# A change to a kernel

A Trainium2 kernel in raw Bass. Each change is traced through the code before it is run; then its result is given, and at the end why.

## The inputs

The reference program's inputs, by name, type and shape:

~~~text
x: float32 [16, 256, 256]
ctx_1024: float32 [16, 120, 256]
g_xattn: float32 [1]
g_ffn: float32 [1]
L0_xattn_pe: float32 [512, 64]
L0_xattn_W_in: float32 [256, 256]
L0_xattn_b_in: float32 [256]
L0_xattn_g_ln: float32 [256]
L0_xattn_beta_ln: float32 [256]
L0_xattn_Wp1: float32 [64, 320]
L0_xattn_bp1: float32 [320]
L0_xattn_Wp2: float32 [320, 256]
L0_xattn_bp2: float32 [256]
L0_xattn_a: float32 [1]
L0_xattn_g1: float32 [256]
L0_xattn_be1: float32 [256]
L0_xattn_W1a: float32 [256, 512]
L0_xattn_b1a: float32 [512]
L0_xattn_W1b: float32 [512, 256]
L0_xattn_b1b: float32 [256]
L0_xattn_g2: float32 [256]
L0_xattn_be2: float32 [256]
L0_xattn_W2a: float32 [256, 512]
L0_xattn_b2a: float32 [512]
L0_xattn_W2b: float32 [512, 256]
L0_xattn_b2b: float32 [256]
L0_ffn_Wm: float32 [256, 256]
L0_ffn_bm: float32 [256]
L0_ffn_expert_emb: float32 [32, 16]
L0_ffn_W1: float32 [16, 32, 128]
L0_ffn_b1: float32 [16, 128]
L0_ffn_W2: float32 [16, 128, 32]
L0_ffn_b2: float32 [16, 32]
L0_ffn_Wo: float32 [256, 256]
L0_ffn_bo: float32 [256]
~~~

## The kernel

This version passes the check below. Parts that the changes do not touch are left out, as marked.

~~~python
from contextlib import ExitStack
import numpy as np
import concourse.bass as bass
from concourse import mybir
ALU = mybir.AluOpType
ACT = mybir.ActivationFunctionType
AX = mybir.AxisListType
F32 = mybir.dt.float32
F16 = mybir.dt.float16
NB = 8
NC = 32
CH = 8
L = 316
K1 = 30
W = 256 + K1
SL = CH // 2 * W
TR = 7
SC = 64.0
EPS = 1e-5
BIG = -1e30
NH = 3
N = 256
C_G1, C_BE1, C_B1A, C_G2, C_BE2, C_B2A = 0, 2, 4, 8, 10, 12
C_BP1, C_BP2, C_A, C_GX, C_GF, C_B2 = 16, 19, 21, 22, 23, 24
C_N = 40
# ... lines 26 to 32 stand in the diff
WT_AT = {32 * b - 7: b for b in range(1, NB)}
LG_AT, EXP_AT = {8: 5, 12: 6, 24: 7}, 26
ROUTE0 = {4: range(0, 4), 5: range(4, 5), 6: range(5, 10), 7: range(10, 14)}
HEADS6, NORM7, TURN7, HEADS7 = 1, (2, 3, 4, 5), 6, 9
KP = 24
def turn2(b):
    return norm2(b)
def turn3(b):
    return norm3(b)
def norm2(b):
    return 8 + b if b < 2 else 6 + 2 * b
def norm3(b):
    return 11 + 2 * b if b < 6 else 16 + b
def chunks(s):
    return range(UPTO.get(s - 1, 0), UPTO.get(s, 0))
def turn_ahead(c):
    return c // 8 + 5 if c % 8 == 6 and c < NC - 8 else None
def last(c):
    return c % 8 == 7
def transposer_uses():
    out = [("conv", 0, 0), ("conv", 0, 1)]
    out += [("turn", turn2(s), k) for s in range(3) for k in range(2)]
    for s in range(2, NB):
        out += [("turn", turn3(s - 2), k) for k in range(2)]
        out += [("head", s - 2, g) for g in range(2)]
        if s + 1 < NB:
            out += [("turn", turn2(s + 1), k) for k in range(2)]
    out += [("turn", 22, 0), ("turn", 22, 1), ("wt", 0, 0), ("head", 6, 0), ("head", 6, 1),
            ("turn", 23, 0), ("turn", 23, 1), ("head", 7, 0), ("head", 7, 1)]
    return out
def output_uses():
    out = []
    for n in range(N + 1):
        if n in WT_AT:
            out.append(("wt", WT_AT[n]))
        if n in LG_AT:
            out.append(("lg", LG_AT[n]))
        if n >= 1:
            out.append(("down", n - 1))
        if n >= 32 and n % 32 in FIN:
            out.append(("fin", 4 * (n // 32 - 1) + FIN.index(n % 32)))
    return out
def flamingo_kernel(nc, xd, ctxT, peT, wp1, wp2, win, w1a, w1b, w2a, w2b, wm, wo,
                    ew1, ew2, eb, cols, rows, ident, ramp, tvec, ones, out):
    with ExitStack() as ctx:
        def sb(name, cols_, dt=F32):
            return ctx.enter_context(nc.sbuf_tensor(name, [128, cols_], dt))
        def sem(name):
            return ctx.enter_context(nc.semaphore(name))
        XR = sb("XR", 8192)
        DC = sb("DC", 8192)
        RA = sb("RA", 16384)
        WK = sb("WK", 11264)
        W1 = {h: sb("W1" + h, 2048, F16) for h in "hl"}
        W2 = {h: sb("W2" + h, 2048, F16) for h in "hl"}
        WM = {h: sb("WM" + h, 512, F16) for h in "hl"}
        WO = {h: sb("WO" + h, 512, F16) for h in "hl"}
        EB = {h: sb("EB" + h, 64, F16) for h in "hl"}
        EW1 = sb("EW1", 2048, F16)
        EW2 = sb("EW2", 512)
        CV = sb("CV", C_N)
        BR = sb("BR", 768, F16)
        RB = sb("RB", 256)
        ON = sb("ON", 512, F16)
# ... lines 97 to 114 left out
        Z = RA[:, 8192:12288].bitcast(F16).rearrange("p (s j l b) -> p s j l b", s=2, j=128, l=2)
        ZS = RA[:, 12288:14336].bitcast(F16).rearrange("p (j x) -> p j x", j=128)
# ... lines 117 to 125 left out
        S = {h: WK[:, 6144 + 1024 * j:6144 + 1024 * j + 1024].bitcast(F16) for j, h in enumerate("hl")}
# ... lines 127 to 185 left out
        s_zx = [sem(f"s_zx{u}") for u in range(4)]
# ... lines 187 to 190 left out
        p_conv, p_flip, p_head, p_lg, p_wt, p_be = (sem("p_" + n) for n in ("conv", "flip", "head", "lg", "wt", "be"))
        p_up, p_down, p_fin = (sem("p_" + n) for n in ("up", "down", "fin"))
        a_tanh, a_w1h, a_hid, a_ea, a_wnd, a_br = (sem("a_" + n) for n in ("tanh", "w1h", "hid", "ea", "wnd", "br"))
        a_zh, a_w2h, a_wm, a_wo, a_eb, a_ew = (sem("a_" + n) for n in ("zh", "w2h", "wm", "wo", "eb", "ew"))
# ... lines 195 to 199 left out
        v_zl, v_dc, v_rc, v_rho = (sem("v_" + n) for n in ("zl", "dc", "rc", "rho"))
        v_rv, v_w2l, v_wm, v_wo, v_eb, v_ew = (sem("v_" + n) for n in ("rv", "w2l", "wm", "wo", "eb", "ew"))
        v_st, v_ag, v_ep, v_nm, v_nb, v_lo, v_sg, v_be = (sem("v_" + n) for n in ("st", "ag", "ep", "nm", "nb", "lo", "sg", "be"))
# ... lines 203 to 221 left out
        def x_place(b):
            at = (0, 1, 0, 2, 1, 0, 1, 0)
            return (XS + [XR[:, 2048:3072]])[at[b]], l_x[0][at[b]], 16 * at[:b + 1].count(at[b])
        def heads_high(b, g):
            return (a_hh, 2 * b + g + 1) if b < 6 else (v_hh, 2 * (b - 6) + g + 1)
        def gated(b):
            return (v_gate, b + 1) if b < 3 else (g_gate, b - 2)
        def summed(n):
            b, g, e = iteration(n)
            return (g_ac, 15 * (n // 16) + e) if e else (v_mul, n + 1)
        def ew_mixed():
            return v_ew, 2
        def sync_program(sp):
            def load_x(key, b):
                where, there, _ = x_place(b) if key == 0 else (XS[b % 2], l_x[1][b % 2], 0)
                sp.dma_start(where.rearrange("p (t n) -> p t n", t=4),
                             xd[512 * b:512 * b + 512, :].rearrange("(t p) n -> p t n", p=128)).then_inc(there, 16)
            def load_T(c):
                if c < TR:
                    sp.wait_ge(s_wp, 64)
                else:
                    sp.wait_ge(p_conv, c - TR + 1)
                for r in range(2):
                    for a in range(2):
                        p0 = 64 * r + K1 * a
                        src = bass.AP(tensor=wpd, offset=(256 * a + 128 * r + 4 * c) * 2 * L, ap=[[1, K1], [L, CH], [1, W]])
                        sp.dma_start(slot(c)[p0:p0 + K1, :, :, :].rearrange("p q i n -> p (q i) n"), src).then_inc(l_T[c % TR], 16)
            def by_part(w):
                return w.rearrange("(k p) n -> p k n", p=128)
            sp.dma_start(RA[0:64, 0:512], peT).then_inc(l_h, 16)
            sp.dma_start(RA[0:64, 512:832], wp1).then_inc(l_h, 16)
            sp.dma_start(CV[:, :], cols).then_inc(l_cv, 16)
            load_x(0, 0)
            sp.dma_start(RA[:, 832:1344], by_part(wp2[0:256, :])).then_inc(l_h2, 16)
            sp.dma_start(RA[0:64, 1344:1600], wp2[256:320, :]).then_inc(l_h2, 16)
            sp.dma_start(RA[:, 1600:2112], tvec).then_inc(l_h2, 16)
            sp.dma_start(DC[:, 0:4096], ctxT).then_inc(l_z, 16)
            sp.dma_start(XR[:, 7168:8192], by_part(win)).then_inc(l_z, 16)
            sp.dma_start(RZ[:, :], rows[:, 0:768]).then_inc(l_z, 16)
            sp.dma_start(RVS, rows[0:33, 768:1536]).then_inc(l_rv, 16)
            sp.dma_start(XR[:, 0:1024], by_part(w1a)).then_inc(l_w1a, 16)
            sp.dma_start(ID[:, :], ident).then_inc(l_id, 16)
            load_x(0, 1)
            sp.dma_start(XR[:, 1024:2048], by_part(w1b)).then_inc(l_w1, 16)
            for i, h in enumerate("hl"):
                sp.wait_ge(v_whs, i + 1)
                for a in range(2):
                    sp.dma_start(wpd.ap()[a, :, i, :].rearrange("(k p) n -> p k n", k=2),
                                 whs[h][:, :, a, :]).then_inc(s_wp, 16)
            load_x(0, 3)
            sp.wait_ge(v_nm, 1)
            load_x(0, 2)
            for c in range(TR):
                load_T(c)
            sp.wait_ge(v_nm, 2)
            load_x(0, 4)
            sp.dma_start(WMS, by_part(wm)).then_inc(l_w2, 16)
            sp.dma_start(WOS, by_part(wo)).then_inc(l_w2, 16)
            sp.dma_start(XR[:, 4096:5120], by_part(w2a)).then_inc(l_w2, 16)
            sp.dma_start(XR[:, 5120:6144], by_part(w2b)).then_inc(l_w2, 16)
            sp.wait_ge(p_ctx, 4)
            sp.dma_start(XR[0:98, 6144:8192], ew1).then_inc(l_w2, 16)
            sp.dma_start(EBF, eb).then_inc(l_w2, 16)
            sp.dma_start(RB[:, :], rows[:, 1536:1792]).then_inc(l_bo, 16)
# ... lines 286 to 303 stand in the diff
                        load_x(1, b)
            sp.wait_ge(p_conv, NC)
            sp.wait_ge(v_out, NB)
            sp.dma_start(TS[96:98, :, :], ones.rearrange("p (h n) -> p h n", h=8)).then_inc(l_one, 16)
            sp.wait_ge(p_flip, NC)
            sp.dma_start(EW2[:, :], ew2).then_inc(l_w3, 16)
            sp.dma_start(RMP[:, :], ramp).then_inc(l_w3, 16)
            def spread_heads(b):
                ht = heads_of(b)
                sp.wait_ge(v_hl, 2 * b + 2)
                for q in range(4):
                    sp.dma_start(TS[64:96, q:8:4, 512 * b:512 * b + 512],
                                 ht["l"][32 * q:32 * q + 32, :].rearrange("p (g n) -> p g n", g=2)).then_inc(s_tl[b], 16)
                sp.wait_ge(*heads_high(b, 1))
                for q in range(4):
                    for r in range(2):
                        sp.dma_start(TS[32 * r:32 * r + 32, q:8:4, 512 * b:512 * b + 512],
                                     ht["h"][32 * q:32 * q + 32, :].rearrange("p (g n) -> p g n", g=2)).then_inc(s_ts[b], 16)
            for s in range(NB):
                if s >= 1 and s + 1 < NB:
                    sp.wait_ge(v_out, 8 + s)
                    load_x(1, s + 1)
                if s >= 2:
                    spread_heads(s - 2)
            def keep_weights(b):
                sp.wait_ge(v_wt, b + 1)
                sp.dma_start(wtd.ap()[b, :, :], weighed(b)).then_inc(s_wt[b], 16)
            def spread_weights(m):
                b, g, e = iteration(2 * m)
                if m >= 4:
                    sp.wait_ge(v_mul, 2 * m - 6)
                if e == 0 and g == 0:
                    sp.wait_ge(s_wt[b], 16)
                for q in range(4):
                    src = bass.AP(tensor=wtd, offset=(128 * b + 32 * q + 16 * g + e) * 512, ap=[[0, 32], [512, 2], [1, 512]])
                    sp.dma_start(WB[m % 4][32 * q:32 * q + 32, :].rearrange("p (e n) -> p e n", e=2), src).then_inc(l_wb[m % 4], 16)
            def store(b, u):
                sp.wait_ge(v_fin, 4 * b + 2 * u + 2)
                r0 = 512 * b + 256 * u
                sp.dma_start(out[r0:r0 + 256, :].rearrange("(t p) n -> p t n", p=128),
                             OB[u].rearrange("p (t n) -> p t n", t=2)).then_inc(s_out[u], 16)
            keep_weights(0)
            for m in range(4):
                if m == 2:
                    sp.wait_ge(p_l2, 16)
                spread_weights(m)
            spread_heads(6)
            for n in range(0, N, 2):
                if n // 2 + 4 < N // 2:
                    spread_weights(n // 2 + 4)
                if n == 12:
                    spread_heads(7)
                if n % 32 == 22 and n // 32 + 1 < NB:
                    keep_weights(n // 32 + 1)
                if n >= 32 and n % 32 in (12, 30):
                    store(n // 32 - 1, n % 32 // 30)
            for u in range(2):
                store(NB - 1, u)
            for u in range(2):
                sp.wait_ge(s_out[u], 16 * NB)
        def tensor_program(pe):
            def take_pt(*use):
                i = pt_at[use]
                if i >= 2:
# ... lines 368 to 422 left out
            def layer1(j, t, w):
                pe.wait_ge(v_lo, 2 * t + 2)
                xt = XT[t % 2]
                for n in range(4):
                    pa = PA[:, 512 * n:512 * n + 512]
                    if j == 3 and n == 2:
                        pe.wait_ge(v_be, 2)
                    if j and (n > 1 or j >= NB):
                        pe.wait_ge(a_silu, 4 * (j - 1) + n + 1)
                    if 5 <= j < NB and n == 0:
                        pe.wait_ge(a_co, UPTO[j - (j < 7)])
                    for i, (k, (a, b)) in enumerate((k, ab) for k in range(2) for ab in THREE):
                        m = pe.matmul(pa, w[a][:, 512 * k + 128 * n:512 * k + 128 * n + 128], xt[b][:, 512 * k:512 * k + 512],
                                      start=(i == 0), stop=(i == 5))
                    m.then_inc(p_l1, 1)
# ... lines 438 to 453 left out
            def conv(c, s):
# ... lines 455 to 464 left out
                if c % 8 == 0:
                    pe.wait_ge(v_zl, c // 8 + 1)
                    pe.wait_ge(s_zx[c // 8], 32)
                for x, (i, k2, m) in enumerate(((0, 0, 32), (1, 0, 16), (1, 1, 16), (0, 1, 32))):
                    for r in range(2):
                        p0, p1 = 64 * r, 64 * r + 2 * K1
                        for q in range(4):
                            j = 4 * c + q
                            z = Z[p0:p1, 0, j, :, :].rearrange("p l b -> p (l b)") if r == k2 else ZS[p0:p1, j, :]
                            a = pe.matmul(CS[c % 2][32 * q:32 * q + m, r, :], z[:, 0:m],
                                          t[p0:p1, q, i, K1 * k2:K1 * k2 + 256], start=(x == 0), stop=(x == 3))
# ... lines 476 to 504 left out
            def first_turn(t):
                pe.wait_ge(v_nm, t + 1)
# ... lines 507 to 538 left out
            pe.wait_ge(v_nm, 1)
# ... lines 540 to 548 left out
            layer1(0, 0, W1)
            for s in range(1, NB + 1):
# ... lines 551 to 568 left out
                if s < NB:
                    layer1(s, s, W1)
                if s < 7:
                    convs(s)
            for s in range(NB):
# ... lines 574 to 582 left out
                layer1(8 + s, turn2(s), W2)
# ... lines 584 to 594 left out
            def up(k):
# ... lines 596 to 599 left out
                elif k >= 2:
# ... lines 601 to 681 left out
        def vector_program(ve):
# ... lines 683 to 698 left out
            def layer1_bias(u, p):
                b = CV[:, (C_B1A, C_B2A)[u]:(C_B1A, C_B2A)[u] + 4]
# ... lines 701 to 731 left out
            def first_norm(b):
                o = 160 + 48 * (b % 3)
                mv, rs = SM[:, o + 24:o + 32], SM[:, o + 32:o + 40]
                x, there, count = x_place(b)
                ve.wait_ge(there, count)
                norm_stats(b, x)
                norm_aggr(b)
                ve.wait_ge(v_ag, b + 1)
                ve.tensor_scalar(rs[:, 0:4], mv[:, 1:8:2], EPS, None, ALU.add)
                ve.tensor_scalar(rs[:, 4:8], mv[:, 1:8:2], 1.0 + EPS, EPS * EPS, ALU.mult, ALU.add).then_inc(v_ep, 1)
            def normed_twice(b):
                o = 160 + 48 * (b % 3)
                ve.wait_ge(g_pow, b + 1)
                if b == 2:
                    ve.wait_ge(g_br, 1)
                apply(x_place(b)[0], XN0[b % 3], SM[:, o + 24:o + 32], SM[:, o + 36:o + 40], v_nm)
            def once_over_twice(b):
                o = 160 + 48 * (b % 3)
                ve.reciprocal(SM[:, o + 40:o + 44], SM[:, o + 36:o + 40]).then_inc(v_rc, 1)
                ve.wait_ge(v_rc, b + 1)
                ve.scalar_tensor_tensor(out=SM[:, o + 40:o + 44], in0=SM[:, o + 40:o + 44], scalar=SC,
                                        in1=SM[:, o + 32:o + 36], op0=ALU.mult, op1=ALU.mult).then_inc(v_rho, 1)
# ... lines 754 to 770 left out
                for g in range(2):
                    ve.wait_ge(p_head, 2 * b + g + 1)
                    ve.tensor_scalar(ht["h"][:, 512 * g:512 * g + 512], pt("head", b, g), 1.0 / SC, None,
                                     ALU.mult).then_inc(v_hh, 1)
            def last_norm(t):
                sm, mv, rs = place(norm3(7))
                if t == 0:
                    ve.wait_ge(g_pow, norm3(7) + 1)
                c0 = 1024 * 7 + 256 * t
                a = ve.tensor_scalar(WSP[:, c0:c0 + 256], XR[:, c0:c0 + 256], mv[:, 2 * t:2 * t + 1], rs[:, t:t + 1],
                                     ALU.subtract, ALU.mult)
                if t == 3:
                    a.then_inc(v_n3, 1)
            def heads_lo(b):
                ht = heads_of(b)
                for g in range(2):
                    ve.wait_ge(*heads_high(b, g))
                    ve.scalar_tensor_tensor(out=ht["l"][:, 512 * g:512 * g + 512], in0=pt("head", b, g), scalar=1.0 / SC,
                                            in1=ht["h"][:, 512 * g:512 * g + 512], op0=ALU.mult,
                                            op1=ALU.subtract).then_inc(v_hl, 1)
            def taps(d):
                ve.wait_ge(p_tap, d + 1)
                if d == 0:
                    ve.wait_ge(a_wnd, 1)
                    ve.wait_ge(g_zero, 1)
                for a in range(2):
                    m = ve.scalar_tensor_tensor(
                        out=whf[:, d, a, 59 + a:315 + a], in0=PB[:, 512 * d + a:512 * d + 512:2],
                        scalar=CV[:, C_BP2 + d:C_BP2 + d + 1], in1=wnd[:, a:512:2], op0=ALU.add, op1=ALU.mult)
                m.then_inc(v_tap, 1)
            def context(p):
                q0 = 2 * (p % 2)
                ve.wait_ge(p_ctx, p + 1)
                ve.tensor_tensor(
                    zf[:, 1024 * p:1024 * p + 1024].rearrange("p (b n) -> p b n", b=4),
                    PA[:, 512 * q0:512 * q0 + 1024].rearrange("p (b n) -> p b n", b=4),
                    row(R_BIN).unsqueeze(1).broadcast_to([128, 4, 256]), ALU.add).then_inc(v_ctx, 1)
            def context_stats(p):
                ve.wait_ge(v_ctx, p + 1)
                for b in range(4):
                    bb = 4 * p + b
                    a = ve.bn_stats(zst[:, 6 * bb:6 * bb + 6], zf[:, 256 * bb:256 * bb + 256])
                a.then_inc(v_zst, 1)
            def context_part(i0, i1):
                for i in range(i0, i1):
                    bb = i % 16
                    x = zf[:, 256 * bb:256 * bb + 256]
                    if i == 16:
                        ve.wait_ge(v_zg, 1)
                        ve.wait_ge(g_zpow, 1)
                    if i < 16:
                        a = ve.scalar_tensor_tensor(out=x, in0=x, scalar=zmv[:, 2 * bb:2 * bb + 1], in1=row(R_GLN),
                                                    op0=ALU.subtract, op1=ALU.mult)
                    else:
                        a = ve.scalar_tensor_tensor(
                            out=zn4[:, :, :, bb].rearrange("p s j -> p j s"), in0=x.rearrange("p (j s) -> p j s", s=2),
                            scalar=zr[:, bb:bb + 1], in1=row(R_BLN).rearrange("p (j s) -> p j s", s=2),
                            op0=ALU.mult, op1=ALU.add)
                    if bb == 15:
                        a.then_inc(v_zg if i < 16 else v_zb, 1)
            def context_lo(u):
                j0, j1 = 32 * u, 32 * u + 32
                ve.wait_ge(a_zh, u + 1)
                ve.tensor_tensor(Z[:, :, j0:j1, 1, :], zn4[:, :, j0:j1, :], Z[:, :, j0:j1, 0, :], ALU.subtract).then_inc(v_zl, 1)
# ... lines 835 to 840 stand in the diff
                ve.wait_ge(v_rho, b + 1)
                if b in (0, 1):
                    ve.wait_ge(v_w1l, 3)
                    ve.wait_ge(p_be, 1)
                elif b in (4, 5):
                    ve.wait_ge(v_w2l, 3)
                    ve.wait_ge(p_be, 2)
                elif b in (6, 7):
                    ve.wait_ge(a_ew, 2)
                    ve.wait_ge(v_eb, 1)
                o = 160 + 48 * (b % 3) + 40
                for t in range(4):
                    a = ve.scalar_tensor_tensor(out=XR[:, 1024 * b + 256 * t:1024 * b + 256 * t + 256],
                                                in0=XN0[b % 3][:, 256 * t:256 * t + 256], scalar=SM[:, o + t:o + t + 1],
                                                in1=PB[:, 256 * t:256 * t + 256], op0=ALU.mult, op1=ALU.add)
                a.then_inc(v_out, 1)
            def gate(b):
                xr = XR[:, 1024 * b:1024 * b + 1024]
                ve.wait_ge(v_out, b + 1)
                ve.wait_ge(v_dc, NC)
                ve.tensor_tensor(xr, xr, DC[:, 1024 * b:1024 * b + 1024], ALU.mult).then_inc(v_gate, 1)
            def second_sum(b):
                xs = XS[b % 2]
                ve.wait_ge(l_x[1][b % 2], 16 * (b // 2 + 1))
                ve.scalar_tensor_tensor(out=xs, in0=XR[:, 1024 * b:1024 * b + 1024], scalar=GXS, in1=xs,
                                        op0=ALU.mult, op1=ALU.add).then_inc(v_sum, 1)
            def second_out(b):
                ve.wait_ge(p_l2, 9 + b)
                ve.wait_ge(v_sum, b + 1)
                ve.scalar_tensor_tensor(out=XR[:, 1024 * b:1024 * b + 1024], in0=PB[:, :], scalar=GXS, in1=XS[b % 2],
                                        op0=ALU.mult, op1=ALU.add).then_inc(v_out, 1)
            def g16(ap):
                return ap.rearrange("p (a e) -> p a e", e=16)
            def b16(ap):
                return ap.unsqueeze(2).broadcast_to([128, 32, 16])
            def less_max(b, p):
                ve.wait_ge(p_lg, b + 1)
                ve.tensor_reduce(rm0, g16(p), AX.X, ALU.max).then_inc(v_max, 1)
                ve.wait_ge(v_max, b + 1)
                ve.wait_ge(s_tl[b], 64)
                ve.tensor_tensor(g16(ranked(b)), g16(p), b16(rm0), ALU.subtract).then_inc(v_rd, 1)
            def route(b, i):
                v, RD, RX = 14 * b, ranked(b), weighed(b)
                if i == 0:
                    ve.wait_ge(v_rd, b + 1)
                    if b:
                        ve.wait_ge(v_rt, v)
                    else:
                        ve.wait_ge(l_w3, 32)
                    m = ve.scalar_tensor_tensor(out=RQ, in0=RD, scalar=0.0, in1=RMP[:, :], op0=ALU.is_equal, op1=ALU.mult)
                elif i == 1:
                    ve.wait_ge(v_rt, v + 1)
                    m = ve.tensor_reduce(rm2, g16(RQ), AX.X, ALU.max)
                elif i == 2:
                    ve.wait_ge(v_rt, v + 2)
                    m = ve.tensor_tensor(g16(RF), g16(RQ), b16(rm2), ALU.is_equal)
                elif i == 3:
                    ve.wait_ge(v_rt, v + 3)
                    m = ve.scalar_tensor_tensor(out=RQ, in0=RF, scalar=BIG, in1=RD, op0=ALU.mult, op1=ALU.add)
                elif i == 4:
                    ve.wait_ge(v_rt, v + 4)
                    m = ve.tensor_reduce(rm, g16(RQ), AX.X, ALU.max)
                elif i == 5:
                    ve.wait_ge(a_exp, b + 1)
                    m = ve.tensor_reduce(rs_, g16(RX), AX.X, ALU.add)
                elif i == 6:
                    ve.wait_ge(v_rt, v + 5)
                    m = ve.tensor_tensor(g16(RQ), g16(RQ), b16(rm), ALU.is_equal)
                elif i == 7:
                    ve.wait_ge(v_rt, v + 6)
                    m = ve.reciprocal(rr, rs_)
                elif i == 8:
                    ve.wait_ge(v_rt, v + 7)
                    m = ve.tensor_tensor(RQ, RQ, RMP[:, :], ALU.mult)
                elif i == 9:
                    ve.wait_ge(v_rt, v + 8)
                    m = ve.tensor_tensor(g16(RX), g16(RX), b16(rr), ALU.mult)
                elif i == 10:
                    ve.wait_ge(v_rt, v + 9)
                    m = ve.tensor_reduce(rm2, g16(RQ), AX.X, ALU.max)
                elif i == 11:
                    ve.wait_ge(v_rt, v + 11)
                    m = ve.tensor_tensor(g16(RQ), g16(RQ), b16(rm2), ALU.is_equal)
                elif i == 12:
                    ve.wait_ge(v_rt, v + 12)
                    m = ve.tensor_tensor(RF, RF, RQ, ALU.add)
                else:
                    ve.wait_ge(v_rt, v + 13)
                    if b:
                        ve.wait_ge(p_wt, b)
                    m = ve.tensor_tensor(WH, RX, RF, ALU.mult)
                m.then_inc(v_rt, 1)
            ve.wait_ge(l_cv, 16)
            ve.tensor_scalar(SM[:, 8:10], CV[:, C_G1:C_G1 + 2], SC, None, ALU.mult)
            ve.tensor_scalar(SM[:, 10:12], CV[:, C_G2:C_G2 + 2], SC, None, ALU.mult).then_inc(v_sg, 1)
            ve.wait_ge(a_tanh, 1)
            ve.tensor_scalar(SM[:, 4:6], SM[:, 2:4], 1.0 / SC, None, ALU.mult).then_inc(v_gs, 1)
            first_norm(0)
            ve.wait_ge(a_ea, 1)
            ve.tensor_scalar(SM[:, 1:2], SM[:, 0:1], -1.0, None, ALU.mult).then_inc(v_ea, 1)
            normed_twice(0)
            taps(0)
            taps(1)
            ve.wait_ge(v_tap, 2)
            ve.tensor_scalar(whs["h"], whf, SC, None, ALU.mult).then_inc(v_whs, 1)
            ve.wait_ge(v_whs, 1)
            split_lo(whf, whs["h"], whs["l"], v_whs)
            context(0)
            context_stats(0)
            ve.wait_ge(l_rv, 16)
            ve.tensor_scalar(RVS, RVS, SC, None, ALU.mult).then_inc(v_rv, 1)
            turn_lo(0)
            once_over_twice(0)
            context(1)
            ve.wait_ge(v_sg, 1)
            for k in range(2):
                c0, c1 = 512 * k, 512 * k + 512
                ve.wait_ge(a_w1h, k + 1)
                split_lo(XR[:, c0:c1], W1["h"][:, c0:c1], W1["l"][:, c0:c1], v_w1l, G1S[k])
            context(2)
            first_norm(1)
            context(3)
            layer1_bias(0, PT[:, 0:4])
            ve.wait_ge(a_w1h, 3)
            split_lo(XR[:, 1024:2048], W1["h"][:, 1024:2048], W1["l"][:, 1024:2048], v_w1l)
            normed_twice(1)
            once_over_twice(1)
            for p in range(1, 4):
                context_stats(p)
            turn_lo(1)
            first_norm(2)
            ve.wait_ge(v_zst, 4)
            for bb in range(16):
                a = ve.bn_aggr(zmv[:, 2 * bb:2 * bb + 2], zst[:, 6 * bb:6 * bb + 6])
            a.then_inc(v_zag, 1)
            ve.wait_ge(v_zag, 1)
            ve.tensor_scalar(zr, zmv[:, 1:32:2], EPS, None, ALU.add).then_inc(v_zep, 1)
            first_out(0)
            normed_twice(2)
            once_over_twice(2)
            first_norm(3)
            for s in range(2, NB):
                if s < 5:
                    turn_lo(s)
                if s == 3:
# ... lines 986 to 992 stand in the diff
                    context_part(*CTX[s][1])
                if s == 5:
                    ve.wait_ge(a_wm, 1)
                    split_lo(WMS, WM["h"][:, :], WM["l"][:, :], v_wm)
                    ve.wait_ge(a_wo, 1)
                    split_lo(WOS, WO["h"][:, :], WO["l"][:, :], v_wo)
                    for i, (c0, c1, scale) in enumerate(((0, 512, G2S[0]), (512, 1024, G2S[1]), (1024, 2048, SC))):
                        ve.wait_ge(a_w2h, i + 1)
                        split_lo(XR[:, 4096 + c0:4096 + c1], W2["h"][:, c0:c1], W2["l"][:, c0:c1], v_w2l, scale)
                if s == 6:
# ... lines 1003 to 1018 stand in the diff
                    ve.wait_ge(a_ew, 1)
                    p0, p1 = ((32, 64), (96, 98))[s - 5]
                    split_lo(XR[p0:p1, 6144:8192], EW1[p0:p1, :], EW1[p0:p1, :], v_ew)
            gate(0)
            gated_stats(0)
            norm_shift(norm2(0))
            gate(1)
            gated_stats(1)
            turn_lo(turn2(0))
            norm_shift(norm2(1))
            first_out(7)
            gate(2)
            for s in range(NB):
                if s >= 1:
                    turn_lo(turn2(s))
                    if s + 1 < NB:
                        gated_stats(s + 1)
                        norm_shift(norm2(s + 1))
                for i in ROUTE0.get(s, ()):
                    route(0, i)
                if s >= 1:
                    second_out(s - 1)
                if s >= 2:
                    turn_lo(turn3(s - 2))
                if s >= 1:
                    third_stats(s - 1)
                second_sum(s)
                if s >= 2:
                    heads_lo(s - 2)
                if s >= 1:
                    norm_shift(norm3(s - 1))
                if s >= 3:
                    less_max(s - 3, PB[:, 0:512])
            def down(n):
                b, g, e = iteration(n)
                dst = PR[n % 3] if e else AC[g]
                ve.wait_ge(p_down, n + 1)
                if n % 2 == 0:
                    ve.wait_ge(l_wb[n // 2 % 4], 64 * (n // 8 + 1))
                if e == 0 and b:
                    ve.wait_ge(g_cm, 2 * (b - 1) + g + 1)
                elif e and n > 3:
                    m = n - 3 if (n - 3) % 16 else n - 4
                    ve.wait_ge(*summed(m))
                ve.scalar_tensor_tensor(out=dst, in0=po("down", n), scalar=col(C_B2 + e),
                                        in1=WB[n // 2 % 4][:, 512 * (n % 2):512 * (n % 2) + 512],
                                        op0=ALU.add, op1=ALU.mult).then_inc(v_mul, 1)
                if n == N - 1:
                    ve.wait_ge(v_mul, N)
                    ve.wait_ge(*summed(n - 1))
                    ve.tensor_tensor(AC[g], AC[g], dst, ALU.add).then_inc(v_mul, 1)
                    ve.wait_ge(v_mul, N + 1)
                    ve.tensor_copy(combined(b, g)["h"], AC[g]).then_inc(v_cm, 1)
                    ve.wait_ge(v_cm, 2 * NB)
                    ve.tensor_tensor(combined(b, g)["l"], AC[g], combined(b, g)["h"], ALU.subtract).then_inc(v_cl, 1)
                elif e == 15:
                    ve.wait_ge(*summed(n))
                    if b + g > 1:
                        ve.wait_ge(p_fin, 4 * (b + g - 1))
                    ve.tensor_copy(combined(b, g)["h"][:, :], AC[g]).then_inc(v_cm, 1)
            def weights(b, bank):
                ve.wait_ge(p_wt, b + 1)
                ve.tensor_copy(weighed(b), bank).then_inc(v_wt, 1)
# ... lines 1082 to 1119 left out
        def scalar_program(ac):
# ... lines 1121 to 1131 left out
            def layer1(j, bcol, tiles=range(4)):
                for n in tiles:
                    pa = PA[:, 512 * n:512 * n + 512]
                    ac.wait_ge(p_l1, 4 * j + n + 1)
                    if j and n == 0:
                        ac.wait_ge(p_l2, j)
                    ac.activation(S["h"][:, 512 * n:512 * n + 512], pa, ACT.Silu, scale=1.0 / SC, bias=col(bcol + n))
                    if j:
                        ac.wait_ge(g_slo, 4 * j + n - 3)
                    ac.activation(SF[n], pa, ACT.Silu, scale=1.0 / SC, bias=col(bcol + n)).then_inc(a_silu, 1)
            def conv_sums(c):
                ac.wait_ge(p_conv, c + 1)
                if c >= 2:
                    ac.wait_ge(p_flip, c - 1)
                ac.activation(CO[c % 2].rearrange("p (r n) -> p r n", r=2), CS[c % 2], ACT.Copy, scale=1.0 / SC).then_inc(a_co, 1)
            def heads(b):
                ht = heads_of(b)
                for g in range(2):
                    bank = pt("head", b, g)
                    ac.wait_ge(p_head, 2 * b + g + 1)
                    ac.activation(ht["h"][:, 512 * g:512 * g + 512], bank, ACT.Copy, scale=1.0 / SC).then_inc(a_hh, 1)
            def normed(i, src, dst, done):
                o = 160 + 48 * (i % 3) + 32
                ac.wait_ge(v_nb, i - 7)
                for t in range(4):
                    a = ac.activation(dst[:, 256 * t:256 * t + 256], src[:, 256 * t:256 * t + 256], ACT.Identity,
                                      scale=SM[:, o + t:o + t + 1], bias=SM[:, o + 4 + t:o + 5 + t])
                a.then_inc(done, 1)
            def gated_norm(b):
                ac.wait_ge(*((p_turn, 2 * turn2(b - 1) + 2) if b else (v_wo, 1)))
                normed(norm2(b), XR[:, 1024 * b:1024 * b + 1024], XN, a_n2)
            def third_norm(b):
                normed(norm3(b), XR[:, 1024 * b:1024 * b + 1024], WSP[:, 1024 * b:1024 * b + 1024], a_n3)
            def exp(b):
                ac.wait_ge(v_rd, b + 1)
                ac.wait_ge(s_ts[b], 128)
                ac.activation(weighed(b), ranked(b), ACT.Exp, scale=1.0 / SC).then_inc(a_exp, 1)
            ac.wait_ge(l_cv, 16)
            ac.activation(SM[:, 2:4], CV[:, C_GX:C_GX + 2], ACT.Tanh).then_inc(a_tanh, 1)
            for n in range(3):
                m = 128 if n < 2 else 64
                ac.wait_ge(p_hid, n + 1)
                ac.activation(hid[0:m, 512 * n:512 * n + 512], PA[0:m, 512 * n:512 * n + 512], ACT.Silu,
                              bias=CV[0:m, C_BP1 + n:C_BP1 + n + 1]).then_inc(a_hid, 1)
            ac.activation(SM[:, 0:1], col(C_A), ACT.Exp).then_inc(a_ea, 1)
            ac.wait_ge(v_ea, 1)
            ac.wait_ge(l_h2, 48)
            ac.activation(wnd, RA[:, 1600:2112], ACT.Exp, scale=SM[:, 1:2]).then_inc(a_wnd, 1)
            ac.wait_ge(l_w1a, 16)
            ac.wait_ge(v_sg, 1)
            for k in range(2):
                split_hi(XR[:, 512 * k:512 * k + 512], W1["h"][:, 512 * k:512 * k + 512], a_w1h, G1S[k])
            turn(0)
            ac.wait_ge(v_rv, 1)
            ac.wait_ge(g_zero, 2)
            ac.activation(BR[0:1, :], RVS[0:1, :], ACT.Copy)
            ac.activation(BR[32:33, :], RVS[32:33, :], ACT.Copy).then_inc(a_br, 1)
            ac.wait_ge(l_w1, 16)
            split_hi(XR[:, 1024:2048], W1["h"][:, 1024:2048], a_w1h)
            ac.wait_ge(v_be, 1)
            layer1(0, C_B1A)
            def context_hi(u):
                j0, j1 = 32 * u, 32 * u + 32
                if u == 0:
                    ac.wait_ge(v_zb, 1)
                ac.activation(Z[:, :, j0:j1, 0, :], zn4[:, :, j0:j1, :], ACT.Copy).then_inc(a_zh, 1)
            def convs_summed(s):
                for c in chunks(s):
# ... lines 1200 to 1205 stand in the diff
                if s == 5:
                    ac.wait_ge(l_w2, 96)
                    split_hi(WMS, WM["h"][:, :], a_wm)
                    split_hi(WOS, WO["h"][:, :], a_wo)
                    for k in range(2):
                        split_hi(XR[:, 4096 + 512 * k:4608 + 512 * k], W2["h"][:, 512 * k:512 * k + 512], a_w2h, G2S[k])
                    split_hi(XR[:, 5120:6144], W2["h"][:, 1024:2048], a_w2h)
                    split_hi(XR[0:98, 6144:8192], EW1[0:98, :], a_ew)
                if s == 6:
                    split_hi(EBF, EB["h"][:, :], a_eb)
                if s == 7:
                    ac.wait_ge(*ew_mixed())
# ... lines 1218 to 1227 stand in the diff
                    convs_summed(s)
            gated_norm(0)
            turn(turn2(0))
            for s in range(NB):
                if s >= 2:
                    third_norm(s - 2)
                if s == 5:
                    exp(0)
                    exp(1)
                if s + 1 < NB:
                    gated_norm(s + 1)
                if s >= 2:
                    turn(turn3(s - 2))
                layer1(8 + s, C_B2A)
                if s >= 2:
                    heads(s - 2)
                if s + 1 < NB:
                    turn(turn2(s + 1))
                else:
                    third_norm(6)
                    turn(turn3(6))
            def gelu(k):
                n, p = divmod(k, 2)
                ac.wait_ge(p_up, k + 1)
                if k == 0:
                    ac.wait_ge(g_slo, 64)
                elif k == 2:
                    ac.wait_ge(p_l2, 16)
                elif k == 4:
                    ac.wait_ge(v_out, 16)
                ac.activation(HB[n % NH][:, 1024 * p:1024 * p + 1024], pre(k)[:, :], ACT.Gelu, scale=1.0 / SC).then_inc(a_gelu, 1)
            gelu(0)
            gelu(1)
            for b in range(2, 5):
                exp(b)
            for n in range(N + 1):
                if n == EXP_AT:
                    for b in range(5, NB):
                        exp(b)
                if n + 1 < N:
                    gelu(2 * n + 2)
                    gelu(2 * n + 3)
        def pool_program(po_):
            def power(i):
                o, n = 160 + 48 * (i % 3) + 32, 8 if i < NB else 4
                po_.wait_ge(v_ep, i + 1)
                po_.tensor_tensor(SM[:, o:o + n], SM[:, o:o + n], SM[:, 6:7].broadcast_to([128, n]), ALU.pow).then_inc(g_pow, 1)
            def layer1_lo(j, tiles=range(4)):
                for n in tiles:
                    sh, sl = (S[h][:, 512 * n:512 * n + 512] for h in "hl")
                    po_.wait_ge(a_silu, 4 * j + n + 1)
                    po_.tensor_tensor(sl, SF[n], sh, ALU.subtract).then_inc(g_slo, 1)
            def add_row(x):
                x = x.rearrange("p (t n) -> p t n", n=256)
                return po_.tensor_tensor(x, x, RB[:, :].unsqueeze(1).broadcast_to(list(x.shape)), ALU.add)
            def gate(b):
                xr = XR[:, 1024 * b:1024 * b + 1024]
                po_.wait_ge(v_out, b + 1)
                po_.wait_ge(v_dc, NC)
                po_.tensor_tensor(xr, xr, DC[:, 1024 * b:1024 * b + 1024], ALU.mult).then_inc(g_gate, 1)
            po_.memset(SM[:, 6:7], -0.5).then_inc(g_half, 1)
            po_.memset(whf, 0.0).then_inc(g_zero, 1)
            po_.memset(BR[:, :], 0.0).then_inc(g_zero, 1)
# ... lines 1291 to 1363 left out
def kernel(**inputs):
# ... lines 1365 to 1368 left out
    X, F = "L0_xattn_", "L0_ffn_"
    f32 = np.float32
    ctxT = np.zeros((128, 2, 16, 128), f32)
    for k2 in range(2):
        times = [2 * (2 * K1 - 1 - K1 * k2 - k) + par for par in range(2) for k in range(K1)]
        ctxT[:, :, :, 64 * k2:64 * k2 + 2 * K1] = a["ctx_1024"][:, times, :].reshape(16, 2 * K1, 2, 128).transpose(3, 2, 0, 1)
# ... lines 1375 to 1417 left out
~~~

## The check

Each version is built for the chip and then run in the instruction-level simulator with its race detector on. The run must end, and the outputs must be finite and agree with the reference within bounds. A version can fail by a data race, a semaphore race, a deadlock, NaN or inf, wrong values, a read of memory that it has not written, or a refusal by the build. The simulator fills memory that was never written with NaN and refuses most reads of bytes that still belong to an earlier tile.

## Change 1, to the kernel above

~~~diff
--- before.py
+++ after.py
@@ -26,7 +26,7 @@
 R_BIN, R_GLN, R_BLN = range(3)
 THREE = ("hh", "hl", "lh")
 UPTO = {4: 8, 5: 16, 6: 24, 7: 32}
-CTX = {2: ((0, 3), (3, 11)), 3: ((11, 13), (13, 22)), 4: ((22, 24), (24, 32))}
+CTX = {2: ((0, 3), (3, 11)), 3: ((11, 13), (13, 25)), 4: ((25, 32), (32, 32))}
 ROUTE = (1, 2, 3, 5, 6, 8, 9, 11, 13, 14, 15, 17, 19, 21)
 ROUTE1 = (10, 11, 12, 13, 14, 15, 16, 17, 18, 19, 20, 21, 22, 23)
 FIN = (4, 10, 22, 28)
@@ -286,18 +286,22 @@
             def swap_context(u):
                 sp.wait_ge(v_zl, u + 1)
                 for p0, p1 in ((0, 64), (64, 0)):
-                    sp.dma_start(ZS[p1:p1 + 2 * K1, 32 * u:32 * u + 32, :],
-                                 Z[p0:p0 + 2 * K1, 1, 32 * u:32 * u + 32, :, :].rearrange("p j l b -> p j (l b)")).then_inc(s_zx[u], 16)
+                    sp.dma_start(ZS[p1:p1 + 2 * K1, 32 * u:32 * u + 32, :].rearrange("p j x -> p (j x)"),
+                                 Z[p0:p0 + 2 * K1, 1, 32 * u:32 * u + 32, :, :].rearrange("p j l b -> p (j l b)")).then_inc(s_zx[u], 16)
             for s in range(1, NB + 1):
-                if s in (2, 4, 5):
+                if s in (2, 4):
                     sp.wait_ge(v_nm, s + 1)
-                    load_x(0, 5 if s == 2 else s + 2)
+                    load_x(0, 5 if s == 2 else 6)
                 if s == 4:
-                    for u in range(4):
-                        swap_context(u)
+                    swap_context(0)
                 for c in chunks(s):
                     if c + TR < NC:
                         load_T(c + TR)
+                    if c < 3:
+                        swap_context(c + 1)
+                    if c == 3:
+                        sp.wait_ge(v_nm, 6)
+                        load_x(0, 7)
                 if s == NB - 1:
                     for b in range(2):
                         sp.wait_ge(v_nm, 8 - b)
@@ -835,6 +839,8 @@
             def conv_out(c):
                 f = (CL if last(c) else CF[c % 2]).rearrange("p h (d l b) -> p h d b l", d=CH, l=2)
                 ve.wait_ge(p_flip, c + 1)
+                if c == 0:
+                    ve.wait_ge(v_zl, 4)
                 ve.tensor_reduce(DC4[:, :, CH * c:CH * c + CH, :], f, AX.X, ALU.add).then_inc(v_dc, 1)
             def first_out(b):
                 ve.wait_ge(p_l2, b + 1)
@@ -986,7 +992,7 @@
                     layer1_bias(1, PA[:, 1024:1028])
                 if s < 5:
                     context_part(*CTX[s][0])
-                if s + 1 < NB:
+                if s + 1 < NB and s != 4:
                     normed_twice(s + 1)
                     once_over_twice(s + 1)
                 if s < 5:
@@ -1003,16 +1009,23 @@
                     ve.wait_ge(a_eb, 1)
                     split_lo(EBF, EB["h"][:, :], EB["l"][:, :], v_eb)
                 if s == 4:
-                    for u in range(4):
+                    context_lo(0)
+                first_out(s - 1)
+                if s == 4:
+                    for u in range(1, 4):
                         context_lo(u)
-                first_out(s - 1)
-                if s + 2 < NB:
+                elif s + 2 < NB:
                     first_norm(s + 2)
                 for c in chunks(s):
                     if turn_ahead(c):
                         turn_lo(turn_ahead(c))
                     if c % 8:
                         conv_out(c - 1)
+                    if c == 2:
+                        normed_twice(5)
+                        once_over_twice(5)
+                    if c == 4:
+                        first_norm(6)
                     if last(c):
                         conv_out(c)
                 if s in (5, 6):
@@ -1200,6 +1213,8 @@
                     if turn_ahead(c):
                         turn(turn_ahead(c))
                     conv_sums(c)
+                    if c < 2:
+                        layer1(s, C_B1A, (c + 2,))
             for s in range(1, NB):
                 if s < 5:
                     turn(s)
@@ -1218,10 +1233,11 @@
                     split_hi(XR[96:97, 6144:8192], EW1[96:97, :], a_ew)
                     convs_summed(s)
                 if s == 4:
-                    layer1(s, C_B1A, range(2))
-                    for u in range(4):
-                        context_hi(u)
-                    layer1(s, C_B1A, range(2, 4))
+                    context_hi(0)
+                    context_hi(1)
+                    for n in range(2):
+                        layer1(s, C_B1A, (n,))
+                        context_hi(n + 2)
                 else:
                     layer1(s, C_B1A)
                 if s < 7:
~~~

### Trace

1. The diff, hunk by hunk.
- `CTX`: the `context_part` ranges move: s = 3 runs 11..24, s = 4 runs 25..31 in its first call and nothing in its second. Touches `zf`, `zn4`, `v_zg`, `v_zb`.
- Sync: the `swap_context` access patterns are flattened. `swap_context(1..3)` moves behind `load_T` for c = 0, 1, 2. `load_x(0, 7)` moves from s = 5 to c = 3. Touches `Z`, `ZS`, `s_zx`, `v_zl`, `v_nm`, `p_conv`.
- `conv_out`: a new wait `v_zl >= 4` at c = 0.
- VectorE: `normed_twice(5)` and `once_over_twice(5)` leave the head of s = 4.
- VectorE: `context_lo(1..3)` moves behind `first_out(3)`; the two norm calls go to c = 2, `first_norm(6)` to c = 4. Touches `SM`, `XN0`, `XS`, `v_ep`, `g_pow`, `v_rho`.
- `convs_summed`: `layer1(s, C_B1A, (c + 2,))` after `conv_sums(c)` for c < 2. Touches `PA` columns 1024..2047, `S`, `SF`, `a_silu`, `a_co`.
- ScalarE s = 4: `context_hi` interleaved with `layer1` tiles 0 and 1. Touches `a_zh`.

2. `CTX`. The ranges 0..2, 3..10, 11..12, 13..24, 25..31 cover 0..31 once, in order. `v_zg` rises at i = 15 and is awaited at i = 16, both in s = 3. `v_zb` rises at i = 31, in s = 4. The empty `range(32, 32)` emits nothing. The counts are unchanged.

3. Shapes of the swap. `Z` is 4096 fp32, or 8192 fp16, per partition: s = 2, j = 128, l = 2, b = 16. With s fixed at 1, 32 values of j form a run of 1024 elements. `ZS` is 4096 fp16 with x = 32, so 32 values of j are also 1024 contiguous elements. Both sides are [60, 1024] fp16 without a cast, legal from SP. Two DMAs give `s_zx[u]` = 32, matching `pe.wait_ge(s_zx[c // 8], 32)`.

4. ScalarE order. `chunks(4)` is c = 0..7, so `c < 2` fires only at s = 4. The stream is `context_hi(0)`, `context_hi(1)`, tile 0, `context_hi(2)`, tile 1, `context_hi(3)`, `conv_sums(0)`, tile 2, `conv_sums(1)`, tile 3. `a_silu` still climbs 17, 18, 19, 20 in tile order, and `a_zh` 1..4. Tile 2 now needs `p_conv >= 1`, and tile 3 needs `p_conv >= 2`.

5. Does TensorE need tiles 2 and 3 before it runs conv 0 and 1? Its printed order is `layer1(s, s, W1)`, then `convs(s)`. Conv 0 waits on `v_zl >= 1` and `s_zx[0] >= 32`. Both follow from `context_lo(0)`, which needs only `a_zh >= 1`, and from `swap_context(0)`. `layer1(5)` waits on `a_silu` 19 and 20 after `convs(4)`, which is satisfiable. Where layer 2 of block 4 stands among the convs is in lines 438–504 and 551–568, which are left out. The printed lines give a cycle here only if it precedes conv 1.

6. Is there a cycle through `first_out(3)`? It stands before `context_lo(1..3)` and waits on `p_l2 >= 4` and `v_rho >= 4`. The latter came from `once_over_twice(3)` at s = 2. In the passing code `first_out(3)` follows `context_lo(0..3)`; now fewer VectorE instructions precede it. Of the `v_zl` counts, conv 0..7 need only `v_zl >= 1`, which is raised earlier, and `p_l2` reaches 4 without them if layer 2 of block 3 stands before those convs. ScalarE's tiles 0 and 1, ahead of `context_hi(2)` and `context_hi(3)`, wait on `p_l1` 17 and 18, `p_l2 >= 4` and `g_slo` 13 and 14, none of which depends on `v_zl`.

7. Sync queue at s = 4. The order is: wait `v_nm >= 5`, `load_x(0, 6)`, `swap_context(0)`, then `load_T(7)` (`p_conv >= 1`), swap 1 (`v_zl >= 2`), `load_T(8)`, swap 2, `load_T(9)`, swap 3 (`v_zl >= 4`), `load_T(10)` (`p_conv >= 4`), wait `v_nm >= 6`, `load_x(0, 7)`, `load_T(11)`. `v_nm` = 5 comes from `normed_twice(4)` at s = 3. `v_nm` = 6 now comes at c = 2, after `conv_out(1)`, which needs `p_flip >= 2`. Convs 0..6 use slots loaded before the loop. Conv 7 needs `load_T(7)`, which is issued before all these waits. Conv 8 finds `s_zx[1]` issued at c = 0. No wait points back at itself.

8. The x buffers. With `at = (0, 1, 0, 2, 1, 0, 1, 0)`, block 7 shares `XS[0]` with block 5. Its last reader is `apply` in `normed_twice(5)`, which raises `v_nm` to 6, and the load waits for that value. `first_norm(7)` at s = 5 waits for 16 × 4 = 64 on the same semaphore, with loads 0, 2, 5, 7 each gated by the previous reader. Block 6 in `XS[1]` awaits 48 and is loaded after `v_nm >= 5`. Both overwrites are ordered.

9. `SM` slots and `XN0`. Block 6 uses slot 0 (o = 160), as block 3 does. `first_norm(6)` writes o + 24..39, whose last earlier readers are `normed_twice(3)` and `once_over_twice(3)` at s = 2. It now runs later than before. `normed_twice(5)` writes `XN0[2]` and `once_over_twice(5)` writes o + 40..43 of slot 2, both last read by `first_out(2)` at s = 3; these also only move later. The order on `v_nm`, `v_rc`, `v_rho`, `v_ag` and `v_ep` is 5 before 6 before 7, so each count keeps its meaning. `normed_twice(6)` at s = 5 follows `first_norm(6)` at c = 4 and waits on `g_pow >= 7`.

10. Does the turn of block 5 come too early? `turn_ahead(6)` = 5, so `turn_lo(5)` and `turn(5)` come at c = 6. `first_turn` waits on `v_nm >= t + 1` = 6, delivered at c = 2, ahead of it. The pool order of `power(5)`, `power(6)` and `layer1_lo` is left out (lines 1291–1363). `power(6)` is needed only at s = 5; `layer1_lo(4)` tiles 2 and 3 need conv 0 and 1 only.

11. `conv_out(0)` writes `DC4` shortly after `context_lo(3)` reads `zn4` on the same engine. Whether the two alias is in lines left out. The added wait `v_zl >= 4` fires on completion of `context_lo(3)` and orders them in any case. It stands after all four increments in VectorE's program, so it can be met.

12. Can convs race with the later writes into `Z` and `ZS`? Conv c reads j = 4c..4c + 3, so c = 0..7 read j < 32, while `context_hi(u)`, `context_lo(u)` and swap u for u ≥ 1 write j ≥ 32. The ranges are disjoint. Each group's reads wait on `v_zl >= c // 8 + 1` and `s_zx`.

13. PSUM. ScalarE reads `PA` tiles 2 and 3 while TensorE runs convs into `CS` and the flips. The Trainium skill, page "PSUM — Partial Sum Buffer", states that two engines on one bank and quadrant collide. The placement of `CS`, `CF` and `CL` is left out. The printed wait `a_co >= UPTO[j - (j < 7)]` stands at `n == 0` of `layer1`, ahead of all four tiles. Tiles 2 and 3 also wait on `a_silu`, and the conv buffers likely lie in the first `PA` banks. Those were read by tiles 0 and 1, ahead of `conv_sums(0)`. The rewrite of tiles 2 and 3 in `layer1(5)` waits on `a_silu` 19 and 20.

14. Weighing. The printed lines show no cycle, no changed count and no unordered access. The riskiest new access is `load_x(0, 7)` over `XS[0]`, closed by `sp.wait_ge(v_nm, 6)`, followed by `conv_out(0)`, closed by `ve.wait_ge(v_zl, 4)`. The remaining risks are a deadlock through TensorE's unseen order and a bank conflict on `PA`; neither is supported by a printed line. The forecast is a pass.

Verdict before the run: it passes the check (chance of passing: 66 in 100).

### Result

The version passed the check. It also gave the right result on a Trainium2 chip.

## Why change 1 passed

A near version failed with a data race:

~~~text
RaceCondition: Single-core race (core 0)
WRITE(DC) without proper synchronization with prior op READ(DC) which is DVE instruction #203, but this WRITE is only synchronized with DVE instructions through #202.
Prior Instruction I-10486 : DVE TensorTensor wait:S[a_zh]>=2 out=[dt.float16@RA_set+17424:[[32768, 128], [4096, 2], [32, 32], [1, 16]]] in=[dt.float32@DC_set+512:[[8192, 128], [2048, 2], [1, 512]], dt.float16@RA_set+17408:[[32768, 128], [4096, 2], [32, 32], [1, 16]]] op=AluOpType.subtract  update:S[v_zl]++1
[cut]
~~~

From that version to this one:

~~~diff
--- before.py
+++ after.py
@@ -840,4 +840,6 @@
                 f = (CL if last(c) else CF[c % 2]).rearrange("p h (d l b) -> p h d b l", d=CH, l=2)
                 ve.wait_ge(p_flip, c + 1)
+                if c == 0:
+                    ve.wait_ge(v_zl, 4)
                 ve.tensor_reduce(DC4[:, :, CH * c:CH * c + CH, :], f, AX.X, ALU.add).then_inc(v_dc, 1)
             def first_out(b):
~~~

The weak place is `conv_out(0)`. Its `tensor_reduce` writes `DC4` directly after `context_lo(1..3)`, which the change moves behind `first_out(3)`.

The near version's message names the read. `wait:S[a_zh]>=2` with `S[v_zl]++1` is `context_lo(1)`, and its output offset 17424 = 16384 + 32 × 32 + 16 is `Z` at j = 32, l = 1. Its fp32 input at `DC_set+512`, step 2048, shows that `zn4` lies in `DC` (this call reads columns 512..1023 and 2560..3071). The write is cut from the message, but the repair adds a wait in `conv_out(0)` alone and the race is gone, which points to that instruction. The message orders the write only through #202. In the printed order the instruction before `context_lo(1)` is the last of `first_out(3)`, so the `p_flip >= 1` wait covers none of `context_lo(1..3)`.

The rule comes from the message: a write by a VectorE instruction must be synchronized with an earlier VectorE instruction's read of the same bytes, although both are on one engine. The Trainium skill, page "VectorE: DVE Perf Modes", measures this hazard for read-after-write only. Whether this write-after-read harms a chip is not run.

In the original kernel `context_lo(0..3)` stood before `first_out(3)`, so an order that reaches the end of `first_out(3)` would have covered all four reads. `first_norm(6)` also stood between the two, and its `ve.wait_ge(v_ag, b + 1)` on a later VectorE increment likely covered them as well. The change moves that call to `c == 4`, after `conv_out(0)`. The added `ve.wait_ge(v_zl, 4)` replaces the cover. All four increments precede it in VectorE's program, each attached to its `context_lo` instruction, so the wait is met and every read of `zn4` has completed before the write.

The trace in hindsight. Step 11 decided it: `ve.wait_ge(v_zl, 4)` orders `conv_out(0)` behind `context_lo(3)`. The message settles its open point: `zn4` lies in `DC`.

Step 7 is false in "issued before all these waits": `load_T(7)` follows `v_nm >= 5`, `v_zl >= 1` and its own `p_conv >= 1`, and precedes only the later waits. Its conclusion stands.

Step 14 ranked `load_x(0, 7)` first; the near run points to `conv_out`. Step 9 followed `first_norm(6)` without noting the `v_ag` wait that moved with it.

Steps 5, 6 and 10 rested on left-out TensorE and pool order, and step 13 guessed the placement of `CS`. The pass shows no deadlock and no reported bank conflict there.

To carry over. When a call is moved out from between two instructions of one engine in raw Bass, list the waits that leave with it. Then check whether the later instruction writes bytes that the earlier one reads under another name, and that a wait or an explicit drain now covers that read.
